# A change to a kernel

A Trainium2 kernel in Tile for eight cores. Each change is traced through the code before it is run; then its result is given, and at the end why.

## The inputs

From the reference program:

~~~python
kernel_name = 'mk_conv_seq_d2_conv_nchw512_ab2378'
~~~

The reference program's inputs, by name, type and shape, before any split over the cores:

~~~text
x: bfloat16 [8, 512, 32, 32]
L0_conv_norm_w: bfloat16 [512]
L0_conv_norm_b: bfloat16 [512]
L0_conv_qkv_w: bfloat16 [1536, 512]
L0_conv_qkv_b: bfloat16 [1536]
L0_conv_proj_w: bfloat16 [512, 512]
L0_conv_proj_b: bfloat16 [512]
L1_conv_gn_w: bfloat16 [512]
L1_conv_gn_b: bfloat16 [512]
L1_conv_proj_w: bfloat16 [1536, 512]
L1_conv_proj_b: bfloat16 [1536]
L1_conv_out_w: bfloat16 [512, 512]
L1_conv_out_b: bfloat16 [512]
~~~

## The kernel

This version passes the check below.

~~~python
import contextlib
from concourse import bass, mybir
from concourse.libnrt import PhysicalAddress, get_dma_mask_from_physical, logical_to_physical_core_id
from concourse.masks import make_identity
BF = mybir.dt.bfloat16
F32 = mybir.dt.float32
ALU = mybir.AluOpType
ACT = mybir.ActivationFunctionType
ET = mybir.EngineType
EPS = 1e-5
SCALE = 0.125
DEN_MIN, DEN_MAX = 1e-20, 1e20
XT = 8
def input_shard_spec():
    return {}
def kernel(tc, ins, outs):
    nc = tc.nc
    PE, DVE, POOL, SCA, SP = nc.tensor, nc.vector, nc.gpsimd, nc.scalar, nc.sync
    x_in = ins["x"].rearrange("b (k p) h w -> p b k (h w)", p=128)
    out_v = outs[0].rearrange("r (k p) h w -> p r k (h w)", p=128)
    with contextlib.ExitStack() as stack:
        const = stack.enter_context(tc.sbuf_pool(name="const", bufs=1))
        wts = stack.enter_context(tc.sbuf_pool(name="wts", bufs=1))
        act = stack.enter_context(tc.sbuf_pool(name="act", bufs=1))
        pp = stack.enter_context(tc.sbuf_pool(name="pp", bufs=8))
        sm = stack.enter_context(tc.sbuf_pool(name="sm", bufs=3))
        psS = stack.enter_context(tc.psum_pool(name="psS", bufs=2))
        psO = stack.enter_context(tc.psum_pool(name="psO", bufs=1))
        psM = stack.enter_context(tc.psum_pool(name="psM", bufs=2))
        manual = stack.enter_context(contextlib.ExitStack())
        manual.enter_context(tc.manual_schedule(engines={ET.PE, ET.Pool}))
        def m_tile():
            return psM.tile([128, 512], F32, name="ps_m", tag="m")
        obank = [psO.tile([128, 256], F32, name=f"obank{i}") for i in range(2)]
        def s_tile():
            return psS.tile([128, 2, 512], F32, name="ps_s", tag="s")
        ident = const.tile([128, 128], BF, name="ident")
        make_identity(nc, ident[:])
        warm = const.tile([128, 1], F32, name="warm")
        DVE.memset(warm[:], 0.0)
        SCA.activation(warm[:], warm[:], ACT.Exp)
        xs = [act.tile([128, 1024], BF, name=f"xs{k}") for k in range(4)]
        for arm in tc.SwitchCoreId([ET.SP], n=512):
            for k in range(4):
                SP.dma_start(out=xs[k][:], in_=x_in[:, arm.logical % 8, k, :])
        WT = {}
        def load_w(L):
            wq = ins["L0_conv_qkv_w"] if L == 0 else ins["L1_conv_proj_w"]
            wp = ins["L0_conv_proj_w"] if L == 0 else ins["L1_conv_out_w"]
            for s in (1, 0, 2):
                t = WT[L, s] = wts.tile([128, 4, 512], BF, name=f"WT{L}_{s}")
                if L == 0:
                    SP.dma_start_transpose(out=t[:], in_=wq[s * 512:(s + 1) * 512])
                else:
                    for h in range(8):
                        SP.dma_start_transpose(out=t[:, :, h * 64:(h + 1) * 64], in_=wq[h * 192 + s * 64:h * 192 + s * 64 + 64])
            t = wts.tile([128, 4, 512], BF, name=f"WT{L}_3")
            SP.dma_start_transpose(out=t[:], in_=wp[:, :])
            WT[L, 3] = t
        def wsl(L, s, k, o, n=1):
            return WT[L, s][:, k, o * 128:(o + n) * 128]
        vec = const.tile([48, 128], BF, name="vec")
        def rows(name):
            return ins[name].rearrange("(t p) -> t p", p=128)
        SCA.dma_start(out=vec[0:4], in_=rows("L0_conv_norm_w"))
        SCA.dma_start(out=vec[4:8], in_=rows("L0_conv_norm_b"))
        SCA.dma_start(out=vec[8:20], in_=rows("L0_conv_qkv_b"))
        SCA.dma_start(out=vec[20:24], in_=rows("L0_conv_proj_b"))
        load_w(0)
        load_w(1)
        POOL.dma_start(out=vec[24:28], in_=rows("L1_conv_gn_w"))
        POOL.dma_start(out=vec[28:32], in_=rows("L1_conv_gn_b"))
        pb = ins["L1_conv_proj_b"].rearrange("(t two s d) -> s t two d", two=2, s=3, d=64)
        for s in range(3):
            POOL.dma_start(out=vec[32 + 4 * s:36 + 4 * s].rearrange("t (two d) -> t two d", two=2), in_=pb[s])
        POOL.dma_start(out=vec[44:48], in_=rows("L1_conv_out_b"))
        def group_matrix(name, val):
            g = const.tile([128, 128], F32, name=name)
            POOL.memset(g[:], val)
            gv = g[:].rearrange("p (g e) -> p g e", e=16)
            POOL.affine_select(out=gv, in_=gv, compare_op=ALU.is_ge, fill=0.0, base=0,
                               pattern=[[-16, 8], [0, 16]], channel_multiplier=1)
            POOL.affine_select(out=gv, in_=gv, compare_op=ALU.is_ge, fill=0.0, base=15,
                               pattern=[[16, 8], [0, 16]], channel_multiplier=-1)
            return g
        G = group_matrix("G", 1.0 / 16.0)
        GS = group_matrix("GS", 1.0 / 16384.0)
        G34 = group_matrix("G34", 0.75 / 16.0)
        ones = const.tile([128, 1], BF, name="ones")
        POOL.memset(ones[:], 1.0)
        mhalf = const.tile([128, 4], F32, name="mhalf")
        POOL.memset(mhalf[:], -0.5)
        wz = const.tile([128, 512], BF, name="wz")
        DVE.memset(wz[:], 0.0)
        def pe_warm(n):
            ps = s_tile()
            for i in range(n):
                PE.matmul(ps[:, i % 2, :], wz[:, 0:128], wz[:], start=True, stop=True)
        vecT = const.tile([128, 48], F32, name="vecT")
        vecB = const.tile([128, 48], BF, name="vecB")
        biasT, biasB, bprime = {}, {}, {}
        for L in range(2):
            biasT[L] = const.tile([128, 12], F32, name=f"biasT{L}")
            biasB[L] = const.tile([128, 4], BF, name=f"biasB{L}")
            bprime[L] = const.tile([128, 4], F32, name=f"bprime{L}")
        def bias_block(L, ss):
            vo = 24 * L
            ps = m_tile()
            for s in ss:
                for o in range(4):
                    for k in range(4):
                        PE.matmul(ps[:, s * 4 + o:s * 4 + o + 1], wsl(L, s, k, o),
                                  vecB[:, vo + 4 + k:vo + 5 + k], start=(k == 0), stop=(k == 3))
            for s in ss:
                sl = slice(s * 4, s * 4 + 4)
                DVE.tensor_tensor(out=biasT[L][:, sl], in0=ps[:, sl], in1=vecT[:, vo + 8 + s * 4:vo + 12 + s * 4], op=ALU.add)
                if s == 2:
                    DVE.tensor_copy(out=biasB[L][:], in_=biasT[L][:, 8:12])
        def bprime_block(L):
            ps = m_tile()
            for o in range(4):
                for k in range(4):
                    PE.matmul(ps[:, o:o + 1], wsl(L, 3, k, o), biasB[L][:, k:k + 1],
                              start=(k == 0), stop=(k == 3))
            DVE.tensor_tensor(out=bprime[L][:], in0=ps[:, 0:4], in1=vecT[:, 24 * L + 20:24 * L + 24], op=ALU.add)
        def gn_scale(L, ps):
            gs = sm.tile([128, 4, 2], F32, name=f"gs{L}", tag="gs", bufs=1)
            DVE.tensor_copy(out=gs[:], in_=ps)
            va = sm.tile([128, 4], F32, name=f"va{L}", tag="va", bufs=1)
            DVE.tensor_tensor(out=va[:], in0=gs[:, :, 0], in1=gs[:, :, 0], op=ALU.mult)
            DVE.scalar_tensor_tensor(out=va[:], in0=gs[:, :, 1], scalar=EPS, in1=va[:], op0=ALU.add, op1=ALU.subtract)
            rs = sm.tile([128, 4], F32, name=f"rs{L}", tag="rs", bufs=1)
            POOL.tensor_tensor(out=rs[:], in0=va[:], in1=mhalf[:], op=ALU.pow)
            a = sm.tile([128, 4], F32, name=f"ga{L}", tag="ga", bufs=1)
            DVE.tensor_tensor(out=a[:], in0=rs[:], in1=vecT[:, 24 * L:24 * L + 4], op=ALU.mult)
            return gs, a
        def gn_apply(L, src, gs, a):
            hs = [act.tile([128, 1024], BF, name=f"h{L}_{k}", tag=f"h{k}") for k in range(4)]
            nb = sm.tile([128, 4], F32, name=f"nb{L}", tag="nb", bufs=1)
            DVE.scalar_tensor_tensor(out=nb[:], in0=gs[:, :, 0], scalar=-1.0, in1=a[:], op0=ALU.mult, op1=ALU.mult)
            for half in range(2):
                sl = slice(half * 512, half * 512 + 512)
                for k in range(4):
                    if half == 0 and k == 2:
                        SCA.activation(hs[k][:, sl], src[k][:, sl], ACT.Identity, bias=nb[:, k:k + 1], scale=a[:, k:k + 1])
                    else:
                        DVE.tensor_scalar(out=hs[k][:, sl], in0=src[k][:, sl], scalar1=gs[:, k, 0:1],
                                          scalar2=a[:, k:k + 1], op0=ALU.subtract, op1=ALU.mult)
            return hs
        den = act.tile([128, 2, 16, 4], F32, name="den")
        y1 = [act.tile([128, 1024], BF, name=f"y1_{k}") for k in range(4)]
        sqj = act.tile([128, 1024], BF, name="sqj")
        mv = sm.tile([128, 4, 2], F32, name="mv", tag="mv", bufs=1)
        m2 = sm.tile([128, 4], F32, name="m2", tag="m2", bufs=1)
        for k in (0, 2, 3):
            st = sm.tile([128, 2, 6], F32, name=f"st{k}", tag=f"st{k}", bufs=1)
            for half in range(2):
                DVE.bn_stats(out=st[:, half, :], in_=xs[k][:, half * 512:(half + 1) * 512])
            DVE.bn_aggr(out=mv[:, k, :], in_=st[:].rearrange("p a b -> p (a b)"))
        SCA.activation(sqj[:], xs[1][:], ACT.Copy, scale=1.0 / 1024.0, accum_out=mv[:, 1, 0:1])
        SCA.activation(sqj[:], xs[1][:], ACT.Square, scale=1.0 / 32.0, accum_out=mv[:, 1, 1:2])
        DVE.tensor_tensor(out=m2[:], in0=mv[:, :, 0], in1=mv[:, :, 0], op=ALU.mult)
        DVE.memset(m2[:, 1:2], 0.0)
        pe_warm(20)
        ps = m_tile()
        pvec = ps[:].bitcast(BF)[:, 0:48]
        PE.transpose(pvec, vec[:], ident[0:48, 0:48])
        DVE.tensor_copy(out=vecT[:], in_=pvec)
        DVE.tensor_copy(out=vecB[:], in_=pvec)
        psg = m_tile()
        psgv = psg[:, 0:8].rearrange("p (k c) -> p k c", c=2)
        PE.matmul(psgv, G[:], mv[:], start=True, stop=False, skip_group_check=True)
        PE.matmul(psgv[:, :, 1], G[:], m2[:], start=False, stop=True, skip_group_check=True)
        gs0, a0 = gn_scale(0, psgv)
        pe_warm(8)
        bias_block(0, (1, 0))
        st1 = [sm.tile([128, 3, 6], F32, name=f"st1_{k}", tag=f"st1_{k}", bufs=1) for k in range(4)]
        lastsum = sm.tile([128, 4, 2], F32, name="lastsum", tag="lastsum", bufs=1)
        ps1 = {}
        def gn1_partial():
            mv1 = sm.tile([128, 4, 2], F32, name="mv1", tag="mv1", bufs=1)
            for k in range(4):
                DVE.bn_aggr(out=mv1[:, k, :], in_=st1[k][:].rearrange("p a b -> p (a b)"))
            m21 = sm.tile([128, 4], F32, name="m21", tag="m21", bufs=1)
            DVE.tensor_tensor(out=m21[:], in0=mv1[:, :, 0], in1=mv1[:, :, 0], op=ALU.mult)
            DVE.tensor_tensor(out=mv1[:, :, 1], in0=m21[:], in1=mv1[:, :, 1], op=ALU.add)
            ps1[0] = m_tile()[:, 0:8].rearrange("p (k c) -> p k c", c=2)
            PE.matmul(ps1[0], G34[:], mv1[:], start=True, stop=False)
        exact = {}
        def layer(L, h, order, plan, emit_out, resid):
            vo = 24 * L
            qT = [act.tile([128, 1024], BF, name=f"qT{L}_{p}", tag=f"qT{p}") for p in range(4)]
            kT = [act.tile([128, 1024], BF, name=f"kT{L}_{p}", tag=f"kT{p}") for p in range(4)]
            V = {}
            for jp in range(4):
                for hh in range(2):
                    V[jp, hh] = act.tile([128, 2, 4, 64], BF, name=f"V{L}_{jp}_{hh}", tag=f"V{jp}_{hh}")
            def qk(s, p, half, eng="dve"):
                ps = m_tile()
                for k in range(4):
                    PE.matmul(ps[:], wsl(L, s, k, p), h[k][:, half * 512:(half + 1) * 512],
                              start=(k == 0), stop=(k == 3))
                dst = (qT if s == 0 else kT)[p][:, half * 512:(half + 1) * 512]
                bias = biasT[L][:, s * 4 + p:s * 4 + p + 1]
                if eng == "act":
                    SCA.activation(dst, ps[:], ACT.Identity, bias=bias)
                else:
                    DVE.tensor_scalar(out=dst, in0=ps[:], scalar1=bias, scalar2=None, op0=ALU.add)
            def vb(jp, hh, eng="dve"):
                ps = m_tile()[:].rearrange("p (j c) -> p j c", j=2)
                for j2 in range(2):
                    jt = jp * 2 + j2
                    for k in range(4):
                        PE.matmul(ps[:, j2, :], h[k][:, jt * 128:(jt + 1) * 128], wsl(L, 2, k, 2 * hh, 2),
                                  start=(k == 0), stop=(k == 3))
                (SCA.copy if eng == "act" else DVE.tensor_copy)(out=V[jp, hh][:], in_=ps.rearrange("p j (h d) -> p j h d", d=64))
            OT = {}
            for iq in range(4):
                OT[iq] = act.tile([128, 4, 256], BF, name=f"OT{L}_{iq}", tag=f"OT{iq}")
            def s_step(p, iq, jp):
                ps = s_tile()
                for j2 in range(2):
                    jt = jp * 2 + j2
                    for c in range(2):
                        for hd in range(2):
                            r = slice(hd * 64, hd * 64 + 64)
                            PE.matmul(ps[c * 64:c * 64 + 64, hd, j2 * 256:(j2 + 1) * 256],
                                      kT[p][r, jt * 128 + c * 64:jt * 128 + c * 64 + 64],
                                      qT[p][r, iq * 256:(iq + 1) * 256], start=True, stop=True)
                P = pp.tile([128, 2, 2, 256], BF, name="P", tag="P")
                SCA.activation(P[:].rearrange("p a b c -> p (a b c)"), ps[:].rearrange("p a b -> p (a b)"),
                               ACT.Exp, scale=SCALE)
                return P
            otiles, asum, tsum, rexp = {}, {}, {}, {}
            def fl(t):
                return t[:].rearrange("p a b c -> p (a b c)")
            def presum(u, jp, P, Pprev):
                if u == 15:
                    return
                if jp == 1:
                    a = sm.tile([128, 2, 2, 256], BF, name="a01", tag="a01", bufs=2)
                    (POOL if L == 0 or u < 9 else DVE).tensor_tensor(out=fl(a), in0=fl(Pprev), in1=fl(P), op=ALU.add)
                    asum[u] = [a]
                elif jp == 3:
                    b = sm.tile([128, 2, 2, 256], BF, name="a23", tag="a23", bufs=2)
                    DVE.tensor_tensor(out=fl(b), in0=fl(Pprev), in1=fl(P), op=ALU.add)
                    if u < 9:
                        a = asum[u][0]
                        DVE.tensor_tensor(out=fl(a), in0=fl(a), in1=fl(b), op=ALU.add)
                    else:
                        asum[u].append(b)
            def av_step(u, p, iq, jp, P):
                if jp == 0:
                    otiles[u] = (obank[0][:], obank[1][:])
                o = otiles[u]
                for j2 in range(2):
                    for half in range(2):
                        for hd in range(2):
                            hg = 2 * p + hd
                            r = slice(half * 64, half * 64 + 64)
                            PE.matmul(o[half][hd * 64:hd * 64 + 64], V[jp, hg // 4][r, j2, hg % 4, :],
                                      P[r, hd, j2, :], start=(jp == 0 and j2 == 0), stop=(jp == 3 and j2 == 1),
                                      skip_group_check=True)
                if jp == 3:
                    t = sm.tile([128, 256], F32, name="t", tag="t")
                    DVE.tensor_copy(out=t[:], in_=o[0])
                    DVE.tensor_tensor(out=t[:], in0=o[1], in1=t[:], op=ALU.add)
                    tsum[u] = t
            def den_finish(u, ps):
                ri = sm.tile([128, 4], F32, name="ri", tag="ri")
                DVE.reciprocal(out=ri[:], in_=ps[:, 0:4])
                rb = sm.tile([128, 2, 2, 64], BF, name="rb", tag="rb")
                (POOL if u < (15 if L == 0 else 9) else DVE).tensor_copy(
                    out=rb[:], in_=ri[:].rearrange("p (h t) -> p t h", h=2).unsqueeze(3).broadcast_to([128, 2, 2, 64]))
                DVE.tensor_copy(out=den[:, L, u, :], in_=ps[:, 0:4])
                rexp[u] = rb
            def den_block(u):
                ps = m_tile()
                parts = [(a, j2) for a in asum.pop(u) for j2 in range(2)]
                for hd in range(2):
                    for it in range(2):
                        for i, (a, j2) in enumerate(parts):
                            PE.matmul(ps[:, hd * 2 + it:hd * 2 + it + 1], a[:, hd, j2, it * 128:(it + 1) * 128], ones[:],
                                      start=(i == 0), stop=(i == len(parts) - 1))
                den_finish(u, ps)
            dlast = []
            def den_direct(jp, P):
                if jp == 0:
                    dlast.append(m_tile())
                ps = dlast[0]
                for j2 in range(2):
                    for hd in range(2):
                        for it in range(2):
                            g = hd * 2 + it
                            PE.matmul(ps[:, g:g + 1], P[:, hd, j2, it * 128:(it + 1) * 128], ones[:],
                                      start=(jp == 0 and j2 == 0 and g == 0), stop=(jp == 3 and j2 == 1 and g == 3),
                                      skip_group_check=True)
                if jp == 3:
                    den_finish(15, ps)
            def norm_block(u, p, iq):
                pv = m_tile()[:].bitcast(BF)[:, 0:256].rearrange("p (t c) -> p t c", t=2)
                rb = rexp.pop(u)
                for it in range(2):
                    PE.transpose(pv[:, it, :], rb[:, it].rearrange("p h d -> p (h d)"), ident[:])
                DVE.tensor_tensor(out=OT[iq][:, p, :], in0=pv.rearrange("p t c -> p (t c)"), in1=tsum.pop(u)[:], op=ALU.mult)
            def proj(iq, o2, ps=None, ks=range(4)):
                if ps is None:
                    ps = m_tile()[:].rearrange("p (o t) -> p o t", o=2)
                res = resid(iq, o2)
                if res is not None and 0 in ks:
                    for oo in range(2):
                        PE.matmul(ps[:, oo, :], ident[:], res[oo], start=(oo == 0), stop=False, skip_group_check=True)
                for k in ks:
                    for oo in range(2):
                        PE.matmul(ps[:, oo, :], wsl(L, 3, k, o2 * 2 + oo), OT[iq][:, k, :],
                                  start=(res is None and k == 0 and oo == 0), stop=(k == 3 and oo == 1), skip_group_check=True)
                if 3 not in ks:
                    return
                for oo in range(2):
                    o = o2 * 2 + oo
                    emit_out(iq, o, ps[:, oo, :], bprime[L][:, o:o + 1])
            if L == 1:
                exact.update(qT=qT, kT=kT, V=V, OT=OT)
            env = dict(qk=qk, vb=vb, proj=proj, bprime=lambda: bprime_block(L), bias=lambda ss: bias_block(L, ss))
            fill = plan(env)
            qk(1, 0, 0, "dve")
            qk(0, 0, 0, "act")
            qk(1, 0, 1, "dve")
            steps = [(u, p, iq, jp) for u, (p, iq) in enumerate(order) for jp in range(4)]
            N = len(steps)
            def add(n, f, *a, front=False):
                fl_ = fill.setdefault(n, [])
                fl_.insert(0 if front else len(fl_), lambda: f(*a))
            for u in range(15):
                add(4 * u + 7, den_block, u, front=True)
                if u < 14:
                    add(4 * u + 9, norm_block, u, *order[u], front=True)
            Ps = {}
            av_at = {}
            for m in range(N):
                av_at.setdefault(m + (4 if m % 4 == 0 else 3), []).append(m)
            for n in range(N + 3):
                if n < N:
                    u, p, iq, jp = steps[n]
                    Ps[n] = s_step(p, iq, jp)
                    if jp == 1:
                        presum(u, jp, Ps[n], Ps[n - 1])
                for f in fill.get(n, []):
                    f()
                for m in av_at.get(n, []):
                    u, p, iq, jp = steps[m]
                    av_step(u, p, iq, jp, Ps[m])
                    if jp == 3:
                        presum(u, jp, Ps[m], Ps[m - 1])
                    if m == 59 and L == 0:
                        proj(2, 0)
                    if u == 15 and jp == 2:
                        for j in range(3):
                            den_direct(j, Ps[60 + j])
                        norm_block(14, *order[14])
            den_direct(3, Ps[63])
            if L == 0:
                proj(2, 1)
            p3 = [s_tile()[:, 0, :].rearrange("p (o t) -> p o t", o=2) for o2 in range(2)]
            proj(3, 0, p3[0], (0, 1, 2))
            if L == 1:
                proj(3, 1, p3[1], (0, 1, 2))
            norm_block(15, *order[15])
            proj(3, 0, p3[0], (3,))
            proj(3, 1, p3[1], (3,) if L == 1 else range(4))
        def mk(env, L):
            fill = {}
            def at(n, f, *a):
                fill.setdefault(n, []).append(lambda: f(*a))
            qk, vb, proj = env["qk"], env["vb"], env["proj"]
            T = [(0, vb, 0, 0), (1, vb, 1, 0), (2, vb, 2, 0), (3, vb, 3, 0), (5, qk, 0, 0, 1, "act"), (7, qk, 1, 1, 0),
                 (9, qk, 0, 1, 0, "act"), (11, env["bias"], (2,)), (11, qk, 1, 1, 1), (13, vb, 0, 1), (15, qk, 0, 1, 1),
                 (17, vb, 1, 1, "act"), (19, qk, 1, 2, 0), (19, env["bprime"]), (21, qk, 0, 2, 0, "act"),
                 (23, qk, 1, 2, 1), (25, vb, 2, 1, "act"), (27, vb, 3, 1), (29, qk, 1, 3, 0, "act"), (31, qk, 0, 3, 0),
                 (33, qk, 1, 3, 1, "act"), (39, qk, 0, 2, 1), (43, qk, 0, 3, 1)]
            if L == 0:
                T += [(47, proj, 0, 0), (49, proj, 0, 1), (55, proj, 1, 0), (57, proj, 1, 1)]
            else:
                T += [(n + o2, proj, iq, o2) for iq, n in ((0, 46), (1, 54), (2, 62)) for o2 in range(2)]
            for n, f, *a in T:
                at(n, f, *a)
            return fill, at
        order = [(0, i) for i in range(4)] + [(1, i) for i in range(4)] + \
                [(2, 0), (3, 0), (2, 1), (3, 1), (2, 2), (3, 2), (2, 3), (3, 3)]
        deferred = []
        def resid_of(src, first):
            return lambda iq, o2: [src[2 + oo][:, iq * 256:(iq + 1) * 256] for oo in range(2)] if iq >= first and o2 else None
        def out0(iq, o, ps, bias):
            sl = slice(iq * 256, (iq + 1) * 256)
            if iq < 3:
                if iq == 2 and o >= 2:
                    SCA.activation(y1[o][:, sl], ps, ACT.Identity, bias=bias)
                else:
                    DVE.scalar_tensor_tensor(out=y1[o][:, sl], in0=ps, scalar=bias, in1=xs[o][:, sl], op0=ALU.add, op1=ALU.add)
                deferred.append(lambda: DVE.bn_stats(out=st1[o][:, iq, :], in_=y1[o][:, sl]))
            elif o >= 2:
                SCA.activation(y1[o][:, sl], ps, ACT.Identity, bias=bias, accum_out=lastsum[:, o, 0:1])
                SCA.activation(sqj[:, 0:256], ps, ACT.Square, bias=bias, accum_out=lastsum[:, o, 1:2])
            else:
                DVE.scalar_tensor_tensor(out=y1[o][:, sl], in0=ps, scalar=bias, in1=xs[o][:, sl], op0=ALU.add, op1=ALU.add,
                                         accum_out=lastsum[:, o, 0:1])
                DVE.scalar_tensor_tensor(out=sqj[:, 256:512], in0=y1[o][:, sl], scalar=0.0, in1=y1[o][:, sl], op0=ALU.add,
                                         op1=ALU.mult, accum_out=lastsum[:, o, 1:2])
        h0 = gn_apply(0, xs, gs0, a0)
        layer(0, h0, order, lambda env: mk(env, 0)[0], out0, resid_of(xs, 2))
        pe_warm(4)
        for f in deferred:
            f()
        gn1_partial()
        bias_block(1, (1, 0))
        PE.matmul(ps1[0], GS[:], lastsum[:], start=False, stop=True)
        gs1, a1 = gn_scale(1, ps1[0])
        pe_warm(9)
        h1 = gn_apply(1, y1, gs1, a1)
        yo_t = [act.tile([128, 1024 + XT * (iq == 3)], BF, name=f"yo{iq}") for iq in range(4)]
        yo = [t[:, 0:1024].rearrange("p (k t) -> p k t", k=4) for t in yo_t]
        every = []
        for c in range(4):
            every.append(act.tile([128, 8, 1024 + XT * (c == 3)], BF, name=f"every{c}"))
        POOL.memset(every[3][:, :, 1024:1024 + XT], 1.0)
        POOL.memset(yo_t[3][:, 1024:1024 + XT], 1.0)
        def out1(iq, o, ps, bias):
            if iq == 3 and o >= 2:
                SCA.activation(yo[iq][:, o, :], ps, ACT.Identity, bias=bias)
            else:
                DVE.scalar_tensor_tensor(out=yo[iq][:, o, :], in0=ps, scalar=bias, in1=y1[o][:, iq * 256:(iq + 1) * 256],
                                         op0=ALU.add, op1=ALU.add)
        layer(1, h1, order, lambda env: mk(env, 1)[0], out1, resid_of(y1, 3))
        dflat = den[:].rearrange("p a b c -> p (a b c)")
        okt = sm.tile([128, 128], BF, name="okt", tag="okt", bufs=1)
        for i, sl in enumerate((slice(0, 124), slice(124, 128))):
            DVE.tensor_scalar(out=okt[:, sl], in0=dflat[:, sl], scalar1=DEN_MAX, scalar2=None, op0=ALU.is_le)
            DVE.scalar_tensor_tensor(out=okt[:, sl], in0=dflat[:, sl], scalar=DEN_MIN, in1=okt[:, sl], op0=ALU.is_ge, op1=ALU.mult)
            DVE.tensor_reduce(out=yo_t[3][:, 1024 + i:1025 + i], in_=okt[:, sl], axis=mybir.AxisListType.X, op=ALU.min)
        groups = [[[1, 4], [5, 2], [6, 3, 7]], [[1, 4], [5, 2], [6, 3, 7]], [[1, 4], [5, 2], [6, 3], [7]], [[1], [4], [5], [2], [6], [3], [7]]]
        sem_of, nsem = {}, 0
        for c in range(4):
            for g in groups[c]:
                for r in g:
                    sem_of[c, r] = nsem
                nsem += 1
        with tc.collective(replica_groups=[list(range(8))], shared_outs=[e[:] for e in every], sems=nsem) as cc:
            for arm in tc.SwitchCoreId([ET.Pool, ET.SP], n=512):
                r = arm.logical % 8
                base = arm.logical - r
                ph = [logical_to_physical_core_id(base + i, arm.node_id_4, trn_type="TRN2") for i in range(8)]
                masks = [get_dma_mask_from_physical(ph[i], ph[0]) for i in range(8)]
                dst = PhysicalAddress.from_phys(ph[0], node_id=arm.node_id_4)
                for c in range(4):
                    sl = slice(c * 256, (c + 1) * 256)
                    if r != 0:
                        cc.remote_dma(every[c][:, r, :], yo_t[c][:], remote_sem=cc.sems[sem_of[c, r]], pid=dst.pnc,
                                      routing_id=dst.rid, dma_engine_mask=masks[r])
                        continue
                    if c == 0:
                        cc.wait_entry_barrier(synchronizes=[e[:] for e in every])
                    SP.dma_start(out=out_v[:, 0, :, sl], in_=yo[c])
                    for g in groups[c]:
                        cc.wait_inc(cc.sems[sem_of[c, g[0]]], sum(bin(masks[i]).count("1") for i in g),
                                    acquire=[every[c][:, i, :] for i in g])
                        for i in g:
                            SP.dma_start(out=out_v[:, i, :, sl], in_=every[c][:, i, 0:1024].rearrange("p (k t) -> p k t", k=4))
        okall = sm.tile([128, 9], F32, name="okall", tag="okall", bufs=1)
        DVE.tensor_tensor(out=okall[:, 0:8], in0=every[3][:, :, 1024], in1=every[3][:, :, 1025], op=ALU.mult)
        DVE.tensor_tensor(out=okall[:, 8:9], in0=yo_t[3][:, 1024:1025], in1=yo_t[3][:, 1025:1026], op=ALU.mult)
        bad = sm.tile([128, 1], BF, name="bad", tag="bad", bufs=1)
        bads = sm.tile([128, 1], F32, name="bads", tag="bads", bufs=1)
        DVE.tensor_reduce(out=bads[:], in_=okall[:], axis=mybir.AxisListType.X, op=ALU.min)
        DVE.tensor_scalar(out=bad[:], in0=bads[:], scalar1=1.0, scalar2=None, op0=ALU.not_equal)
        psb = m_tile()
        PE.matmul(psb[0:1, 0:1], bad[:], ones[:], start=True, stop=True)
        badi = sm.tile([1, 1], mybir.dt.int32, name="badi", tag="badi", bufs=1)
        DVE.tensor_copy(out=badi[:], in_=psb[0:1, 0:1])
        flag = nc.values_load(badi[0:1, 0:1], min_val=0, max_val=128)
        def exact_layer(L, src, emit):
            qT, kT, V, OT = exact["qT"], exact["kT"], exact["V"], exact["OT"]
            mv = sm.tile([128, 4, 2], F32, name="xmv", tag="mv", bufs=1)
            m2 = sm.tile([128, 4], F32, name="xm2", tag="m2", bufs=1)
            for k in range(4):
                st = sm.tile([128, 2, 6], F32, name=f"xst{k}", tag="st0", bufs=1)
                for half in range(2):
                    DVE.bn_stats(out=st[:, half, :], in_=src[k][:, half * 512:(half + 1) * 512])
                DVE.bn_aggr(out=mv[:, k, :], in_=st[:].rearrange("p a b -> p (a b)"))
            DVE.tensor_tensor(out=m2[:], in0=mv[:, :, 0], in1=mv[:, :, 0], op=ALU.mult)
            DVE.tensor_tensor(out=mv[:, :, 1], in0=mv[:, :, 1], in1=m2[:], op=ALU.add)
            psg = m_tile()[:, 0:8].rearrange("p (k c) -> p k c", c=2)
            PE.matmul(psg, G[:], mv[:], start=True, stop=True)
            gs, a = gn_scale(L, psg)
            h = gn_apply(L, src, gs, a)
            for s, dsts in ((0, qT), (1, kT)):
                for p in range(4):
                    for half in range(2):
                        sl = slice(half * 512, half * 512 + 512)
                        ps = m_tile()
                        for k in range(4):
                            PE.matmul(ps[:], wsl(L, s, k, p), h[k][:, sl], start=(k == 0), stop=(k == 3))
                        DVE.tensor_scalar(out=dsts[p][:, sl], in0=ps[:], scalar1=biasT[L][:, s * 4 + p:s * 4 + p + 1],
                                          scalar2=None, op0=ALU.add)
            for jt in range(8):
                ps = m_tile()
                for k in range(4):
                    PE.matmul(ps[:], h[k][:, jt * 128:(jt + 1) * 128], wsl(L, 2, k, 0, 4), start=(k == 0), stop=(k == 3))
                for hh in range(2):
                    DVE.tensor_copy(out=V[jt // 2, hh][:, jt % 2],
                                    in_=ps[:, hh * 256:(hh + 1) * 256].rearrange("p (h d) -> p h d", d=64))
            for hg in range(8):
                p, r = hg // 2, slice(hg % 2 * 64, hg % 2 * 64 + 64)
                for it in range(8):
                    ps = s_tile()
                    for half in range(2):
                        PE.matmul(ps[:, half, :], qT[p][r, it * 128:(it + 1) * 128], kT[p][r, half * 512:(half + 1) * 512],
                                  start=True, stop=True)
                    pf = ps[:].rearrange("p a b -> p (a b)")
                    nm = sm.tile([128, 1], F32, name="nm", tag="nm")
                    rl = sm.tile([128, 1], F32, name="rl", tag="rl")
                    DVE.reduce_max(out=nm[:], in_=pf, axis=mybir.AxisListType.X)
                    DVE.tensor_scalar(out=nm[:], in0=nm[:], scalar1=-SCALE, scalar2=None, op0=ALU.mult)
                    P = pp.tile([128, 2, 2, 256], BF, name="P", tag="P")
                    Pf = P[:].rearrange("p a b c -> p (a b c)")
                    SCA.activation(Pf, pf, ACT.Exp, scale=SCALE, bias=nm[:], accum_out=rl[:])
                    DVE.reciprocal(out=rl[:], in_=rl[:])
                    DVE.tensor_scalar(out=Pf, in0=Pf, scalar1=rl[:], scalar2=None, op0=ALU.mult)
                    pt = m_tile()[:].bitcast(BF)
                    for jt in range(8):
                        PE.transpose(pt[:, jt * 128:(jt + 1) * 128], Pf[:, jt * 128:(jt + 1) * 128], ident[:])
                    PT = pp.tile([128, 2, 2, 256], BF, name="PT", tag="P")
                    PTf = PT[:].rearrange("p a b c -> p (a b c)")
                    DVE.tensor_copy(out=PTf, in_=pt)
                    po = m_tile()[r, 0:128]
                    for jt in range(8):
                        PE.matmul(po, V[jt // 2, hg // 4][:, jt % 2, hg % 4, :], PTf[:, jt * 128:(jt + 1) * 128],
                                  start=(jt == 0), stop=(jt == 7))
                    DVE.tensor_copy(out=OT[it // 2][r, p, it % 2 * 128:it % 2 * 128 + 128], in_=po)
            for iq in range(4):
                for o in range(4):
                    ps = m_tile()[:, 0:256]
                    for k in range(4):
                        PE.matmul(ps, wsl(L, 3, k, o), OT[iq][:, k, :], start=(k == 0), stop=(k == 3))
                    DVE.scalar_tensor_tensor(out=emit(iq, o), in0=ps, scalar=bprime[L][:, o:o + 1],
                                             in1=src[o][:, iq * 256:(iq + 1) * 256], op0=ALU.add, op1=ALU.add)
        with tc.If(flag > 0, preferred_fallthrough_block=False):
            with tc.For_i(0, 8, 1) as b:
                for k in range(4):
                    SP.dma_start(out=xs[k][:], in_=x_in[:, bass.ds(b, 1), k, :].rearrange("p b t -> p (b t)"))
                exact_layer(0, xs, lambda iq, o: y1[o][:, iq * 256:(iq + 1) * 256])
                exact_layer(1, y1, lambda iq, o: yo[iq][:, o, :])
                for c in range(4):
                    SP.dma_start(out=out_v[:, bass.ds(b, 1), :, c * 256:(c + 1) * 256].rearrange("p b k t -> p (b k) t"), in_=yo[c])
~~~

## The check

Each version is built for the chip and then run in the instruction-level simulator with its race detector on. The run must end, and the outputs must be finite and agree with the reference within bounds. A version can fail by a data race, a semaphore race, a deadlock, NaN or inf, wrong values, a read of memory that it has not written, or a refusal by the build. The simulator fills memory that was never written with NaN and refuses most reads of bytes that still belong to an earlier tile. Tile gives a tile its slot at its first write; tiles of one tag take their slots in the order in which the code first writes them, while other ready work may be reordered; a deadlock over slots is found when the kernel is built. The race detector takes semaphore waits and drains, with what follows from them, as order. Queue order serves between TensorE's matmuls and transposes, except in the row-tile case below; on another engine it does not order a compute instruction's write after an earlier compute instruction's read, whatever the distance. It also counts as data races, when nothing orders them, two engines on one PSUM bank and 32-partition quadrant, reads included; two matmuls from different row tiles of one tiling mode into one bank and quadrant; and two Pool instructions in which different Q7 cores both read or both write the same 16 partitions, the cores being counted from each operand's start partition. A wait on an engine's compute instruction covers its earlier compute instructions. Most reads of SBUF or PSUM bytes last written under another tensor's name are refused, padding included.

## Change 1, to the kernel above

~~~diff
--- before.py
+++ after.py
@@ -332,9 +332,10 @@
                 fl_ = fill.setdefault(n, [])
                 fl_.insert(0 if front else len(fl_), lambda: f(*a))
             for u in range(15):
-                add(4 * u + 7, den_block, u, front=True)
+                early = L == 1 and u == 13
+                add(4 * u + 7 - early, den_block, u, front=True)
                 if u < 14:
-                    add(4 * u + 9, norm_block, u, *order[u], front=True)
+                    add(4 * u + 9 - early, norm_block, u, *order[u], front=True)
             Ps = {}
             av_at = {}
             for m in range(N):
@@ -343,14 +344,14 @@
                 if n < N:
                     u, p, iq, jp = steps[n]
                     Ps[n] = s_step(p, iq, jp)
-                    if jp == 1:
+                    if jp == 1 or (jp == 3 and L == 1 and u == 13):
                         presum(u, jp, Ps[n], Ps[n - 1])
                 for f in fill.get(n, []):
                     f()
                 for m in av_at.get(n, []):
                     u, p, iq, jp = steps[m]
                     av_step(u, p, iq, jp, Ps[m])
-                    if jp == 3:
+                    if jp == 3 and not (L == 1 and u == 13):
                         presum(u, jp, Ps[m], Ps[m - 1])
                     if m == 59 and L == 0:
                         proj(2, 0)
@@ -381,7 +382,7 @@
             if L == 0:
                 T += [(47, proj, 0, 0), (49, proj, 0, 1), (55, proj, 1, 0), (57, proj, 1, 1)]
             else:
-                T += [(n + o2, proj, iq, o2) for iq, n in ((0, 46), (1, 54), (2, 62)) for o2 in range(2)]
+                T += [(n + o2, proj, iq, o2) for iq, n in ((0, 46), (1, 54), (2, 60)) for o2 in range(2)]
             for n, f, *a in T:
                 at(n, f, *a)
             return fill, at
@@ -437,7 +438,7 @@
             DVE.tensor_scalar(out=okt[:, sl], in0=dflat[:, sl], scalar1=DEN_MAX, scalar2=None, op0=ALU.is_le)
             DVE.scalar_tensor_tensor(out=okt[:, sl], in0=dflat[:, sl], scalar=DEN_MIN, in1=okt[:, sl], op0=ALU.is_ge, op1=ALU.mult)
             DVE.tensor_reduce(out=yo_t[3][:, 1024 + i:1025 + i], in_=okt[:, sl], axis=mybir.AxisListType.X, op=ALU.min)
-        groups = [[[1, 4], [5, 2], [6, 3, 7]], [[1, 4], [5, 2], [6, 3, 7]], [[1, 4], [5, 2], [6, 3], [7]], [[1], [4], [5], [2], [6], [3], [7]]]
+        groups = [[[1, 4, 5], [2, 6, 3, 7]]] * 2 + [[[1, 4], [5, 2], [6, 3, 7]], [[1], [4], [5], [2], [6], [3], [7]]]
         sem_of, nsem = {}, 0
         for c in range(4):
             for g in groups[c]:
@@ -476,7 +477,8 @@
         PE.matmul(psb[0:1, 0:1], bad[:], ones[:], start=True, stop=True)
         badi = sm.tile([1, 1], mybir.dt.int32, name="badi", tag="badi", bufs=1)
         DVE.tensor_copy(out=badi[:], in_=psb[0:1, 0:1])
-        flag = nc.values_load(badi[0:1, 0:1], min_val=0, max_val=128)
+        flag = nc.values_load(badi[0:1, 0:1], min_val=0, max_val=128,
+                              skip_runtime_bounds_check_because="a count of 128 partitions that is only compared with 0")
         def exact_layer(L, src, emit):
             qT, kT, V, OT = exact["qT"], exact["kT"], exact["V"], exact["OT"]
             mv = sm.tile([128, 4, 2], F32, name="xmv", tag="mv", bufs=1)
~~~

### Trace

1. The hunks, in order.
 - Fill table in `layer`: for L == 1 and u == 13, `den_block` and `norm_block` each move one step earlier (tag "m" of psM, tags "ri" and "rb").
 - Step loop: for L == 1 and u == 13, the jp == 3 call of `presum` moves from the AV loop to just after `s_step` (tag "a23", tiles P), and the old call is guarded off.
 - `mk`: the L == 1 projections of iq 2 move from n = 62, 63 to n = 60, 61 (tag "m", OT[2], yo[2]).
 - `groups`: chunks 0 and 1 go to two groups, chunk 2 to three; `nsem` changes.
 - `values_load`: one new keyword argument.

2. Fill table. `early = L == 1 and u == 13` is a bool, so `4 * u + 7 - early` is 59 - 1 = 58 and `4 * u + 9 - early` is 61 - 1 = 60, both ints that `fill.get(n, [])` finds. For u = 0 the keys are 7 and 9, for u = 14 the den key is 63, all as before. Layer 0 is unaffected, because `L` is the parameter of `layer`.

3. Does `den_block(13)` at n = 58 find both parts of `asum[13]`? The steps of u = 13 are n = 52 to 55. At n = 53, jp == 1 gives `asum[u] = [a]`. At n = 55 the new condition runs `presum(13, 3, Ps[55], Ps[54])`, and since 13 is not below 9 it takes `asum[u].append(b)`. Under the old placing, m = 55 falls at 55 + 3 = 58 in the AV loop, after the fills, so moving only the den block would have popped one part. The moved call is three steps ahead of the pop. The guard `not (L == 1 and u == 13)` stops a second b, and four matmuls per column run: two parts by two j2.

4. Are the rotating tags still first written in a workable order? For "a23", bufs=2: the b of u = 12 comes at m = 51, n = 54; that of u = 13 now at n = 55; that of u = 14 at m = 59, n = 62. The order 12, 13, 14 is kept. The b of u = 13 takes the slot of u = 11, whose last reader is `den_block(11)` at n = 51 on PE, ahead in the manual PE order. The b of u = 14 takes the slot of u = 12, read by `den_block(12)` at n = 55. No slot waits on a later PE instruction.

5. Could the earlier b on DVE wait on something behind it? It reads P of steps 54 and 55, which ACT writes from `s_step` at n = 54 and 55, and PE has issued both before any fill of n = 55. P has 8 slots; P[55] is still held for `av_step` at n = 58, and P[63] is the next to reuse that slot. The read of b ends earlier than before, so P pressure falls rather than rises.

6. `norm_block(13)` at n = 60 pops `rexp` and `tsum`. `rexp[13]` is set by `den_finish` inside the den block at n = 58. `tsum[13]` is set when `av_step` sees jp == 3, m = 55, n = 58, in the AV loop after the fills of 58. Step 60 is later than both, so no KeyError and no unwritten t. The copies out of both obanks are DVE instructions after the last AV matmuls of u = 13, traced by Tile; the new accumulation for u = 14 starts at m = 56, n = 60, in the AV loop after the fills, and depends on those same copies.

7. Now the projection. At n = 60 the plan has put `proj(2, 0)` into fill[60] first; `add(..., front=True)` then does `insert(0, ...)`, giving [norm_block 13, proj(2, 0)]. No other den (odd) or norm (odd) key lands on 60. proj(2, ...) reads OT[2][:, k, :] for k = 0..3: from order, (0,2) is u = 2, (1,2) is u = 6, (2,2) is u = 12 and (3,2) is u = 13. Their norms run at n = 17, 33, 57 and 60. Had the norm stayed at 61, proj at 60 would have read layer 0's OT[2] bytes in row 3, or failed by name; the paired shift by `early` closes that. At n = 61, proj(2, 1) follows. `resid_of(y1, 3)` returns None for iq 2, so `start` is raised at k == 0, oo == 0 only, as the bank rule needs.

8. Banks of tag "m", two slots, in PE order from n = 57: norm 12 at 57, den 13 at 58, norm 13 and proj(2,0) at 60, proj(2,1) at 61, den 14 at 63, dlast at 65, norm 14 at 65. Each but dlast is emptied by DVE with no dependence on a later PE instruction: norm 13's transpose waits for rb, made on DVE from den 13. proj(2,0) waits for OT[2] from norm 13's bank, a different slot in turn, and norm 13's DVE multiply needs only its own transposes and t. dlast holds one slot while norm 14 uses the other, with the projections already past. PE may stall, but no cycle is formed.

9. `out1` for iq 2 takes the DVE branch, reading y1 and bprime[1], and writes yo[2][:, o, :] for o = 0..3 once each. bprime[1] comes from n = 19. Both are before n = 60.

10. Groups. `[[[1, 4, 5], [2, 6, 3, 7]]] * 2` is a one-element list repeated, so chunks 0 and 1 each get two groups; then chunk 2 gets three and chunk 3 seven. The shared inner lists are only read. The loop gives semaphores 0, 1 for c = 0; 2, 3 for c = 1; 4 to 6 for c = 2; 7 to 13 for c = 3, nsem = 14 rather than 17. Every rank 1 to 7 appears once per chunk, so `sem_of[c, r]` is defined for each sender and each slice is stored once.

11. Can a wait be met by a subset of increments? For c = 0, second group, the wait value is the sum of mask bits of ranks 2, 6, 3 and 7, exactly all the increments this semaphore gets. The Trainium skill warns that a shared semaphore lets one DMA's engine completions fill another's count; that bites only where the wait is below the full total, and here the total is awaited in one wait. `acquire` covers the same four slices that the SP stores then read.

12. `values_load`: the value is a count over 128 partitions, between 0 and 128, copied to an int32 tile, and used in `flag > 0`. The removed check never fires on a legal value. The keyword itself belongs to a builder whose lines are not printed; it carries a reason string, and nothing printed speaks against it. It leaves the load and the bounds as they were.

13. Weighing. Every moved producer stays ahead of its consumer, the paired moves agree, and the semaphore totals match their groups. The riskiest new access is the read of OT[2][:, 3, :] by proj at n = 60, closed by `add(4 * u + 9 - early, norm_block, u, *order[u], front=True)`. What remains is the unseen keyword and DVE scheduling around the moved b. The forecast is a pass.

Verdict before the run: it passes the check (chance of passing: 91 in 100).

### Result

The version passed the check.

## Why change 1 passed

A near version failed with a semaphore race:

~~~text
concourse.bass_interp.WorkerRaceCondition: Worker process crashed during simulation: 1 (exit code 1)
Worker 1 raised bass_rust.SemaphoreRace: SP (I-34602) waits for semaphore $102 collective_1_88 >= 16, which can be met by core 1 (I-6613) (incremented it to 16) and also by core 1 (I-6616) (incremented it to 64): on hardware the wait may pass after either.
~~~

From that version to this one (the hunks that bear on the fault; 4 others are left out):

~~~diff
--- before.py
+++ after.py
@@ -438,6 +439,12 @@
             DVE.scalar_tensor_tensor(out=okt[:, sl], in0=dflat[:, sl], scalar=DEN_MIN, in1=okt[:, sl], op0=ALU.is_ge, op1=ALU.mult)
             DVE.tensor_reduce(out=yo_t[3][:, 1024 + i:1025 + i], in_=okt[:, sl], axis=mybir.AxisListType.X, op=ALU.min)
-        arrive = [1, 4, 5, 2, 6, 3, 7]
-        with tc.collective(replica_groups=[list(range(8))], shared_outs=[e[:] for e in every], sems=8) as cc:
+        groups = [[[1, 4, 5], [2, 6, 3, 7]]] * 2 + [[[1, 4], [5, 2], [6, 3, 7]], [[1], [4], [5], [2], [6], [3], [7]]]
+        sem_of, nsem = {}, 0
+        for c in range(4):
+            for g in groups[c]:
+                for r in g:
+                    sem_of[c, r] = nsem
+                nsem += 1
+        with tc.collective(replica_groups=[list(range(8))], shared_outs=[e[:] for e in every], sems=nsem) as cc:
             for arm in tc.SwitchCoreId([ET.Pool, ET.SP], n=512):
                 r = arm.logical % 8
@@ -449,5 +456,5 @@
                     sl = slice(c * 256, (c + 1) * 256)
                     if r != 0:
-                        cc.remote_dma(every[c][:, r, :], yo_t[c][:], remote_sem=cc.sems[r], pid=dst.pnc,
+                        cc.remote_dma(every[c][:, r, :], yo_t[c][:], remote_sem=cc.sems[sem_of[c, r]], pid=dst.pnc,
                                       routing_id=dst.rid, dma_engine_mask=masks[r])
                         continue
@@ -455,7 +462,9 @@
                         cc.wait_entry_barrier(synchronizes=[e[:] for e in every])
                     SP.dma_start(out=out_v[:, 0, :, sl], in_=yo[c])
-                    for i in arrive:
-                        cc.wait_inc(cc.sems[i], bin(masks[i]).count("1"), acquire=[every[c][:, i, :]])
-                        SP.dma_start(out=out_v[:, i, :, sl], in_=every[c][:, i, 0:1024].rearrange("p (k t) -> p k t", k=4))
+                    for g in groups[c]:
+                        cc.wait_inc(cc.sems[sem_of[c, g[0]]], sum(bin(masks[i]).count("1") for i in g),
+                                    acquire=[every[c][:, i, :] for i in g])
+                        for i in g:
+                            SP.dma_start(out=out_v[:, i, :, sl], in_=every[c][:, i, 0:1024].rearrange("p (k t) -> p k t", k=4))
         okall = sm.tile([128, 9], F32, name="okall", tag="okall", bufs=1)
         DVE.tensor_tensor(out=okall[:, 0:8], in0=every[3][:, :, 1024], in1=every[3][:, :, 1025], op=ALU.mult)
~~~

The place most easily broken is the arrival of 28 remote slices on core 0: seven senders, four chunks. `sem_of[c, r] = nsem` with `nsem += 1` after each group gives every chunk and group its own semaphore, 14 in all. Each gets one `cc.wait_inc`, whose count sums `bin(masks[i]).count("1")` over the whole group, so only the full set of that group's increments meets it. `wait_inc` itself executes nothing; the SP stores that read the slices in `acquire=` wait for that count.

The near version used `remote_sem=cc.sems[r]` for all four chunks with `sems=8`. Core 1's four sends thus all raised one semaphore. The message shows SP waiting for >= 16, met by I-6613 (to 16) and also by I-6616 (to 64). Likely these are core 1's sends of chunk 0 and chunk 3; the message does not name them. The uncounted increment was ordered neither after the wait nor after the counted one, so a count of 16 could not say which chunk had landed.

The deciding rule comes from the message: a wait may not be one that one increment can meet and also another, unordered with it; the Trainium skill warns of the same on the DMA page, where its advice is one semaphore per in-flight slot, not one per stream. The kernel before the change had the same `sem_of` scheme, with 17 semaphores. The schedule moves also hold: `presum(13, 3, ...)` at n = 55, den at 58, norm at 60 ahead of `proj(2, 0)`, kept first by `front=True`.

On a chip. No chip run of this version is shown, and a pass in the simulator leaves that open.

The trace in hindsight. The forecast was right. Step 11 decided it: it asked whether a subset of increments can meet a wait and closed it with the full sum over the group, which is the property the near version lacked. Step 10's count of 14 semaphores against 17 recounts correctly, and steps 3, 6 and 7 recount to n = 55, 58 and 60. Step 12 rested on unprinted builder lines for `skip_runtime_bounds_check_because`; the pass settles that the keyword is accepted. It also settles the slot doubt of step 8: no deadlock was found over tag "m".

To carry over. When a change regroups remote arrivals over fewer semaphores, check that each semaphore still serves a single declared wait, whose count is the sum of every increment it will ever receive, or else that each increment a wait does not count is ordered after that wait or after the increments it counts.
